# A change to a kernel

A Trainium2 kernel in raw Bass. Each change is traced through the code before it is run; then its result is given, and at the end why.

## The inputs

From the reference program:

~~~python
kernel_name = 'mk_adj_preln_d1_adj_r2_a1190a'
_drawn_inputs = setup_inputs
def setup_inputs(seed: int=0):
    np.random.seed(seed)
    _w = jnp.asarray
    def _rec_inputs():
        import jax
        import jax.numpy as jnp
        _gk = jax.random.key(seed)
        x = -0.0005207 + 1.001 * jax.random.normal(jax.random.fold_in(_gk, 1), (4096, 128), jnp.float32)
        _a = jax.random.bernoulli(jax.random.fold_in(_gk, 2), 0.00195312, (4096, 4096))
        _a = jnp.logical_or(_a, jnp.eye(4096, dtype=bool))
        _af = _a.astype(jnp.float32)
        _af = _af * jax.random.uniform(jax.random.fold_in(_gk, 3), (4096, 4096), jnp.float32, 0.05, 1)
        adj = _af
        return (x, adj)
    x, adj = _rec_inputs()
    def _L0_gnn_setup():
        import jax, jax.numpy as jnp
        import numpy as np
        D_IN = 128
        D_ATTN = 64
        STEPS = 2
        TOP_P = 0.9
        TAU = 1.0
        LN_EPS = 1e-05
        N_NODES = 4096
        def _top_p_attention(X, W1, W2, W3):
            q = X @ W1.T @ W2.T
            k = X @ W3.T
            logits = q @ k.T / TAU
            probs = jax.nn.softmax(logits, axis=-1)
            idx = jnp.argsort(-probs, axis=-1)
            sp = jnp.take_along_axis(probs, idx, axis=-1)
            cs = jnp.cumsum(sp, axis=-1)
            keep_sorted = cs - sp < TOP_P
            rows = jnp.arange(probs.shape[0])[:, None]
            mask = jnp.zeros(probs.shape, dtype=bool).at[rows, idx].set(keep_sorted)
            A = probs * mask
            return A / jnp.maximum(A.sum(-1, keepdims=True), 1e-12)
        key = jax.random.key(seed)
        ks = jax.random.split(key, 8)
        N, d, da, steps = (N_NODES, D_IN, D_ATTN, STEPS)
        X = jax.random.normal(ks[0], (N, d), dtype=jnp.float32)
        S = jax.random.uniform(ks[1], (N, N), dtype=jnp.float32)
        W1 = jax.random.normal(ks[2], (da, d), dtype=jnp.float32) / np.sqrt(d)
        W2 = jax.random.normal(ks[3], (da, da), dtype=jnp.float32) / np.sqrt(da)
        W3 = jax.random.normal(ks[4], (da, d), dtype=jnp.float32) / np.sqrt(d)
        U1 = jax.random.normal(ks[5], (steps, d, d), dtype=jnp.float32) / np.sqrt(d)
        U2 = jax.random.normal(ks[6], (steps, d, d), dtype=jnp.float32) / np.sqrt(d)
        ln_g = jnp.ones((d,), dtype=jnp.float32)
        ln_b = jnp.zeros((d,), dtype=jnp.float32)
        return {'X': X, 'S': S, 'W1': W1, 'W2': W2, 'W3': W3, 'U1': U1, 'U2': U2, 'ln_g': ln_g, 'ln_b': ln_b}
    _L0_gnn_all = _L0_gnn_setup()
    _L0_gnn_in = {k: v for k, v in _L0_gnn_all.items() if k in ('W1', 'W2', 'W3', 'U1', 'U2', 'ln_g', 'ln_b')}
    del _L0_gnn_all
    return {'x': x, 'adj': adj, 'L0_gnn_W1': _L0_gnn_in['W1'], 'L0_gnn_W2': _L0_gnn_in['W2'], 'L0_gnn_W3': _L0_gnn_in['W3'], 'L0_gnn_U1': _L0_gnn_in['U1'], 'L0_gnn_U2': _L0_gnn_in['U2'], 'L0_gnn_ln_g': _L0_gnn_in['ln_g'], 'L0_gnn_ln_b': _L0_gnn_in['ln_b']}
def setup_inputs(seed=0):
    import zlib
    import numpy as np
    out = dict(_drawn_inputs(seed))
    spreads = {'L0_gnn_ln_g': (1.0, 0.2), 'L0_gnn_ln_b': (0.0, 0.1)}
    factors = {}
    for name, (base, spread) in spreads.items():
        noise = np.random.default_rng([zlib.crc32(name.encode()), seed]).standard_normal(out[name].shape)
        drawn = base * np.exp(spread * noise) if base else spread * noise
        out[name] = jnp.asarray(drawn.astype(out[name].dtype))
    for name, factor in factors.items():
        out[name] = (out[name] * factor).astype(out[name].dtype)
    return out
~~~

## The kernel

This version passes the check below. Parts that the changes do not touch are left out, as marked.

~~~python
import math
from contextlib import ExitStack
import concourse.bass as bass
from concourse import mybir
F32 = mybir.dt.float32
BF16 = mybir.dt.bfloat16
I32 = mybir.dt.int32
U8 = mybir.dt.uint8
ALU = mybir.AluOpType
ACT = mybir.ActivationFunctionType
AX = mybir.AxisListType
P = 128
STEPS = 2
TOP_P = 0.9
LN_EPS = 1e-5
BANK = 512
# ... lines 17 to 26 left out
AHEAD_AGAIN = 14.0
SHRINK = 80.0
FEW = 30.0
LOWEST = -60.0
# ... lines 31 to 39 stand in the diff
    PAIRS = NT // 2
    CHUNK = 2 * BANK
    BUFS = 4
    NC = N // CHUNK
    NB = N // BANK
    JC = 4
# ... lines 46 to 54 stand in the diff
        def sb(name, shape, dt=F32):
            return ctx.enter_context(nc.sbuf_tensor(name, shape, dt))
        def sem(name):
            return ctx.enter_context(nc.semaphore(name))
        ps_logits = ctx.enter_context(nc.psum_tensor("ps_logits", [P, 2, CHUNK], F32))
        ps_turn = ctx.enter_context(nc.psum_tensor("ps_turn", [P, 2, BANK], F32))
        ps_att = ctx.enter_context(nc.psum_tensor("ps_att", [P, BANK], F32))
        ps_adj = ctx.enter_context(nc.psum_tensor("ps_adj", [P, BANK], F32))
        xa = sb("xa", [P, NT, D])
        xf = sb("xf", [P, NT, D])
        bufs = sb("bufs", [P, BUFS, N])
        probs_t = sb("probs_t", [P, NT, 2 * P])
        q_ab = sb("q_ab", [P, N], BF16)
        q_ac = sb("q_ac", [P, N], BF16)
# ... lines 69 to 74 stand in the diff
        fin = sb("fin", [P, 2, 2, 2 * D])
        z_base = fin[:, 0, :, D:2 * D]
        z_pair = sb("z_pair", [P, 2, D])
        eye_sb = sb("eye_sb", [P, P])
        root = sb("root", [P, 1])
        wq2 = sb("wq2", [D, 2, DA])
        wk2 = sb("wk2", [D, 2, DA])
        u_eye = sb("u_eye", [D, 2, 2 * D])
        u_last = sb("u_last", [D, 2, D])
# ... lines 84 to 88 left out
        stat = sb("stat", [P, 6, NT])
# ... lines 90 to 92 left out
        gram_half = sb("gram_half", [P, DA])
        key_gram = sb("key_gram", [DA, DA], BF16)
        key_parts = sb("key_parts", [P, NB + 1])
# ... lines 96 to 100 left out
        below = sb("below", [P, N])
        unused = sb("unused", [P, N], U8)
        q_spread = below[0:DA, 0:N // 2].bitcast(BF16)
        w1_sb = below[0:DA, 0:D]
        w2t_sb = below[0:DA, D:D + DA]
        MOST = NT - 2
        z_most = bufs[:, 0, 0:MOST * D].rearrange("p (t d) -> p t d", d=D)
        adj_rows = xf[:].rearrange("p t d -> p (t d)")
        squares = bufs[:, 1, :].rearrange("p (t d) -> p t d", d=D)
        gain = q_ab[:, 0:2 * D].bitcast(F32)
        shift = q_ab[:, 2 * D:4 * D].bitcast(F32)
# ... lines 112 to 126 left out
        row_sum = sb("row_sum", [P, NT])
        minus_one = sb("minus_one", [P, 1])
        minus_half = sb("minus_half", [P, 1])
        def build_tile(tile, tiles=2):
# ... lines 131 to 142 stand in the diff
        xt_ready = sem("xt_ready")
        xt_copied = sem("xt_copied")
# ... lines 145 to 154 stand in the diff
        exp_ready = sem("exp_ready")
        masked = sem("masked")
        kept_ready = sem("kept_ready")
        gram_ready = sem("gram_ready")
# ... lines 159 to 188 left out
        xa_most_loaded = sem("xa_most_loaded")
        xa_last_loaded = sem("xa_last_loaded")
        xf_most_loaded = sem("xf_most_loaded")
        xf_last_loaded = sem("xf_last_loaded")
        dve_seq = sem("dve_seq")
        pool_seq = sem("pool_seq")
        final_loaded = sem("final_loaded")
# ... lines 196 to 199 left out
        norm_parts = ((z_most, MOST, slice(0, MOST)), (z_pair[:], NT - MOST, slice(MOST, NT)))
        block = ctx.enter_context(nc.Block())
        def fill_of_turn(step, t):
            return FILLS * step + NB * t + 2 * max(0, (t - 1) // 2)
        def fill_of_finish(step, p):
            return fill_of_turn(step, min(2 * p + 2, NT - 1)) + NB
# ... lines 206 to 209 left out
        def passes(step, t):
            return PASSES[0] * t if step == 0 else PASSES[0] * NT + PASSES[1] * t
        STORES = 3
        def stored_before(step, p):
# ... lines 214 to 238 stand in the diff
                if step == 0:
                    sp.dma_start(rows(xa_dram, p), fin[:, 0, :, D:2 * D]).then_inc(stored, 16)
                    sp.dma_start(rows(xf_dram, p), fin[:, 1, :, D:2 * D]).then_inc(stored, 16)
            def load_base(p):
                if p > 0:
                    sp.wait_ge(z_ready, PAIRS + p)
                sp.dma_start(z_base, rows(z_dram, p)).then_inc(z_base_loaded, 16)
            for step in range(STEPS):
# ... lines 247 to 254 left out
                    if step == 1:
                        load_base(p)
                if step == 0:
# ... lines 258 to 293 stand in the diff
                        pe.wait_ge(turn_free, FILLS)
# ... lines 295 to 304 stand in the diff
                product(NB * step + NB - 1)
            def gram_of_keys(step):
                pe.wait_ge(gram_copied, step + 1)
                pe.matmul(ps_adj[:, 0:DA], gram[:], wk2[:, 0, :], start=True, stop=True).then_inc(half_ready, 1)
                pe.wait_ge(half_copied, step + 1)
                pe.matmul(ps_adj[0:DA, DA:2 * DA], wk2[:, 0, :], gram_half[:], start=True, stop=True)\
                    .then_inc(key_gram_ready, 1)
            def moments_of(step):
# ... lines 313 to 318 stand in the diff
                              start=True, stop=True).then_inc(spread_ready, 1)
                pe.wait_ge(key_sum_ready, step + 1)
                for t in range(NT):
                    pe.matmul(ps_turn[:, 0, 2 * t:2 * t + 2], q_ab[:, bass.ts(t, P)], key_sum[:], start=True, stop=True)
                pe.wait_ge(spread_used, NB * (step + 1))
                for t in range(NT):
                    mm = pe.matmul(ps_turn[:, 0, 2 * NT + t:2 * NT + t + 1], q_spread[:, bass.ts(t, P)], ones_half[0:DA, :],
                                   start=True, stop=True)
                mm.then_inc(moments_ready, 1)
            def turn_x(step, g):
                n = NB * step + g
                if n >= 2:
                    pe.wait_ge(xt_copied, n - 1)
                for j in range(BANK // P):
                    mm = pe.transpose(ps_turn[:, g % 2, j * P:(j + 1) * P], xa[:, 4 * g + j, :], eye_sb[:])
                mm.then_inc(xt_ready, 1)
            def product(n):
                pe.wait_ge(xt_copied, n + 1)
                if n >= 2:
                    pe.wait_ge(part1_sub, 2 * (n - 1))
                for w, weight in enumerate((wq2, wk2)):
                    mm = pe.matmul(ps_logits[:, n % 2, w * BANK:(w + 1) * BANK], weight[:].rearrange("p a b -> p (a b)"),
                                   x_t[n % 2], start=True, stop=True)
                mm.then_inc(qk_ready, 1)
            def logits_of(step, t, chunks=range(NC)):
                for c in chunks:
                    n = NC * NT * step + NC * t + c
                    if n >= 2:
                        pe.wait_ge(logits_taken, n - 1)
                    for b in range(2):
                        dst = ps_logits[:, c % 2, b * BANK:(b + 1) * BANK]
                        cols = slice((2 * c + b) * BANK, (2 * c + b + 1) * BANK)
                        for m, (q, k) in enumerate(((q_ab, k_ab), (q_ab, k_ba), (q_ac, k_ca))):
                            mm = pe.matmul(dst, q[:, bass.ts(t, P)], k[:, cols], start=(m == 0), stop=(m == 2))
                    mm.then_inc(logits_ready, 1)
            def turn(step, t):
# ... lines 355 to 357 left out
                for f in range(NB):
                    if base + f >= 2:
                        pe.wait_ge(turn_free, base + f - 1)
                    for j in range(BANK // P):
                        blk = BANK // P * f + j
                        mm = pe.transpose(ps_turn[:, f % 2, j * P:(j + 1) * P], bufs[:, buf, blk * P:(blk + 1) * P],
                                          eye_sb[:])
                    mm.then_inc(turn_full, 1)
            def att_product(step, p, tiles):
                if 0 in tiles:
                    pe.wait_ge(turn_free, fill_of_turn(step, 2 * p + 1) + NB)
                    if PAIRS * step + p > 0:
                        pe.wait_ge(att_copied, PAIRS * step + p)
                for j in tiles:
                    mm = pe.matmul(ps_att[:, 0:2 * P], xa[:, j, :], probs_t[:, j, :], start=(j == 0), stop=(j == NT - 1))
                if NT - 1 in tiles:
                    mm.then_inc(att_done, 1)
            def adj_product(step, p, chunks):
                n = PAIRS * step + p
                xf_in = xa if step == 0 else xf
                for c in chunks:
# ... lines 379 to 381 left out
                    for j in range(JC):
                        mm = pe.matmul(ps_adj[:, 0:2 * P], xf_in[:, JC * c + j, :], adj_buf[:, c % AB, j, :],
# ... lines 384 to 387 left out
                for tile in range(2):
                    mm = pe.matmul(ps_adj[:, tile * P:(tile + 1) * P], xf_in[:, 2 * p + tile, :], eye_sb[:], start=False,
                                   stop=(tile == 1), skip_group_check=True)
                mm.then_inc(adj_done, 1)
            def finish(step, p):
# ... lines 393 to 395 left out
                for b, (src, ready) in enumerate(((att_t, att_copied), (adj_out_t, adj_copied))):
                    pe.wait_ge(ready, n + 1)
                    pe.wait_ge(turn_free, base + b - 1)
                    for tile in range(2):
                        mm = pe.matmul(ps_turn[:, b, tile * 2 * D:tile * 2 * D + width], src[:, tile * P:(tile + 1) * P],
                                       (u_eye if step == 0 else u_last)[:, b, :], start=True, stop=True)
                    mm.then_inc(turn_full, 1)
# ... lines 403 to 415 stand in the diff
                    pe.wait_ge(xf_last_loaded, 16)
                for t in range(NT + 1):
                    p, odd = t // 2, t % 2
# ... lines 419 to 421 left out
                    if ahead:
                        logits_of(step, t + 3, range(0, 2))
# ... lines 424 to 427 left out
                    if ahead:
                        logits_of(step, t + 3, range(2, NC))
# ... lines 430 to 437 left out
        def _(act):
            def load_rows(t):
                if t > 0:
                    act.wait_ge(rows_summed, t)
                act.dma_start(adj_rows, adj[t * P:(t + 1) * P, :]).then_inc(rows_loaded, 16)
# ... lines 443 to 479 stand in the diff
                    act.wait_ge(qk_ready, n - 1)
                act.activation(x_t[n % 2], ps_turn[:, n % 2, :], ACT.Copy).then_inc(xt_copied, 1)
            def copy_grams(step):
                act.wait_ge(gram_ready, step + 1)
                act.activation(gram[:], ps_att[:, 0:D], ACT.Copy).then_inc(gram_copied, 1)
                act.wait_ge(half_ready, step + 1)
                act.activation(gram_half[:], ps_adj[:, 0:DA], ACT.Copy).then_inc(half_copied, 1)
                act.wait_ge(key_gram_ready, step + 1)
                act.activation(key_gram[:], ps_adj[0:DA, DA:2 * DA], ACT.Copy).then_inc(key_gram_copied, 1)
            def exp_of(step, t):
                n, buf = NT * step + t, t % BUFS
                act.wait_ge(max_ready, n + 1)
                for half in range(2):
                    cols = slice(half * (N // 2), (half + 1) * (N // 2))
                    act.activation(bufs[:, buf, cols], bufs[:, buf, cols], ACT.Exp, bias=neg_max[:, buf:buf + 1],
                                   accum_out=half_mass[:, buf, half:half + 1]).then_inc(exp_ready, 1)
            def evaluate(step, t):
# ... lines 497 to 503 left out
                act.activation(unused[:], bufs[:, buf, :], ACT.Relu, scale=-1.0, bias=point[:, buf, 0:1],
                               accum_out=raw[:, buf, 0:1]).then_inc(eval_ready, 1)
# ... lines 506 to 508 left out
                act.activation(unused[:], bufs[:, buf, :], ACT.Sign, scale=-1.0, bias=point[:, buf, 0:1],
                               accum_out=raw[:, buf, 1:2]).then_inc(eval_ready, 1)
            def count_again(step, t):
# ... lines 512 to 514 left out
                act.activation(unused[:], bufs[:, buf, :], ACT.Sign, scale=-1.0, bias=point[:, buf, 3:4],
                               accum_out=raw[:, buf, 2:3]).then_inc(eval_ready, 1)
            def take_turned(step, t):
                base, par = fill_of_turn(step, t), t % 2
                for f in range(NB):
                    act.wait_ge(turn_full, base + f + 1)
                    act.activation(probs_t[:, 4 * f:4 * f + 4, par * P:(par + 1) * P],
                                   ps_turn[:, f % 2, :].rearrange("p (j i) -> p j i", i=P),
                                   ACT.Copy).then_inc(turn_free, 1)
            def copy_adj(step, p):
# ... lines 525 to 528 left out
                act.activation(adj_out_t[:], ps_adj[:, 0:2 * P], ACT.Copy).then_inc(adj_copied, 1)
            def copy_att(step, p):
                n = PAIRS * step + p
                act.wait_ge(att_done, n + 1)
                act.activation(att_t[:], ps_att[:, 0:2 * P], ACT.Copy).then_inc(att_copied, 1)
            def take_finished(step, p, b):
# ... lines 535 to 545 left out
                for tile in range(2):
                    last = act.activation(fin[:, b, tile, 0:width], ps_turn[:, b, tile * 2 * D:tile * 2 * D + width],
                                          ACT.Copy, scale=inv[:, bass.ds(2 * p + tile, 1)])
                    last.then_inc(fin_ready, 1)
                act.drain().then_inc(turn_free, 1)
            def square(half):
                act.wait_ge(final_stat, 4 * half + 1)
                z, _, tiles = norm_parts[half]
                act.activation(squares[:, tiles, :], z, ACT.Square).then_inc(final_stat, 1)
            def root(half):
                act.wait_ge(final_stat, 4 * half + 3)
                tiles = norm_parts[half][2]
# ... lines 558 to 570 stand in the diff
                    count_again(step, 0)
                    evaluate(step, 1)
                for t in range(NT):
                    p, odd = t // 2, t % 2
                    if t > 0:
                        if step == 0:
                            load_rows(t)
# ... lines 578 to 584 left out
                    if t + 2 < NT:
                        exp_of(step, t + 2)
# ... lines 587 to 606 left out
        def _(pool):
# ... lines 608 to 612 left out
            def add_z(step, p):
# ... lines 614 to 619 left out
                if step == 0:
                    pool.tensor_tensor(z_pair[:], z_pair[:], xa[:, bass.ts(p, 2), :], ALU.add).then_inc(z_ready, 1)
# ... lines 622 to 625 left out
            def link(ins):
                links[0] += 1
                ins.then_inc(pool_seq, 1)
                pool.wait_ge(pool_seq, links[0])
            def beside(ins):
                links[0] += 1
                ins.then_inc(pool_seq, 1)
# ... lines 633 to 666 left out
            def first_guess(step, t):
# ... lines 668 to 671 left out
                of = slice(t, t + 1)
# ... lines 673 to 690 left out
                link(pool.tensor_scalar(minus_log_n, qi, qi, base[:, of], mul, sub))
                link(pool.tensor_scalar(minus_log_n, minus_log_n, 0.0, None, low))
                pool.sem_inc(density_ready, 1)
            def next_guess(step, t):
# ... lines 695 to 704 left out
                beside(pool.tensor_scalar(few, found, N - FEW, 2.0, ALU.is_gt, mul))
                link(pool.tensor_scalar(found, found, (AHEAD if step == 0 else 0.0) - N / 2.0, 8.0 * N, add, low))
# ... lines 707 to 730 left out
            def last_guess(step, t):
# ... lines 732 to 743 left out
                link(pool.tensor_scalar(move, move, count, 1.0, mul, low))
                link(pool.tensor_scalar(move, move, -0.8, None, high))
                link(pool.tensor_scalar(grown, move, tilt, 1.0, mul, add))
# ... lines 747 to 763 stand in the diff
                first_guess(step, 1)
                if step == 1:
                    last_guess(step, 0)
# ... lines 767 to 782 left out
            pool.wait_ge(final_loaded, 64)
            pool.tensor_tensor(xf[:], xf[:], shift.unsqueeze(1).to_broadcast([P, NT, D]), ALU.add).then_inc(shifted, 1)
        @block.vector
        def _(dve):
            chain = [0]
            def link(ins):
                chain[0] += 1
                ins.then_inc(dve_seq, 1)
                dve.wait_ge(dve_seq, chain[0])
# ... lines 792 to 838 stand in the diff
                    .then_inc(key_sum_ready, 1)
            def spread_moments(step):
                for g in range(NB):
                    n = NB * step + g
                    cols = slice(g * BANK, (g + 1) * BANK)
                    dve.wait_ge(spread_ready, n + 1)
                    dve.tensor_tensor(q_spread[:, cols], (ps_att, ps_adj)[g % 2][0:DA, :], q_ab[0:DA, cols], ALU.mult)\
                        .then_inc(spread_used, 1)
            def take(step, t, c):
                n, buf = NT * step + t, t % BUFS
                dve.wait_ge(logits_ready, NC * n + c + 1)
                if c == 0 and n >= BUFS:
                    last = n - BUFS
                    dve.wait_ge(turn_full, fill_of_turn(last // NT, last % NT) + NB)
                if c == 0 and n > 0:
                    dve.wait_ge(max_ready, n)
                dve.tensor_scalar(bufs[:, buf, c * CHUNK:(c + 1) * CHUNK], ps_logits[:, c % 2, :], 1.0, None,
                                  ALU.mult, ALU.max, accum_out=chunk_max[:, c:c + 1]).then_inc(logits_taken, 1)
            def maximum(step, t):
                n, buf = NT * step + t, t % BUFS
                dve.wait_ge(logits_taken, NC * n + NC)
                dve.tensor_reduce(neg_max[:, buf:buf + 1], chunk_max[:], AX.X, ALU.max, negate=True)\
                    .then_inc(max_ready, 1)
            assert NC == 4
            mul, add, sub, is_lt, is_le, is_ge, is_gt = (ALU.mult, ALU.add, ALU.subtract, ALU.is_lt, ALU.is_le,
# ... lines 864 to 869 left out
            def all_bad(other=lambda: None):
                link(dve.transpose(bad_t[:], bad[:]))
                link(dve.tensor_reduce(bad_any[:, 0:1], bad_t[:], AX.X, ALU.max))
# ... lines 873 to 877 left out
                dve.tensor_reduce(bad_any[0:1, 5:6], bad_any[0:1, 0:4], AX.X, ALU.max).then_inc(dve_seq, 1)
# ... lines 879 to 881 left out
            def window_cut(e, par, between=lambda: None):
                total, top = mass_of[:, par:par + 1], top_of[:, par:par + 1]
                link(dve.scalar_tensor_tensor(out=below[:], in0=e, scalar=top, in1=e, op0=is_le, op1=mul, accum_out=tail))
                link(dve.tensor_scalar(lack, total, TOP_P - 1.0, tail, mul, add))
                width = N // PIECES
# ... lines 887 to 909 left out
                link(dve.scalar_tensor_tensor(out=flags[:], in0=left, scalar=none, in1=right, op0=add, op1=is_ge,
                                              accum_out=bad[:, 0:1]))
# ... lines 912 to 936 left out
            def general_cut(e, par):
# ... lines 938 to 940 left out
                with dve.Fori(0, BISECTIONS) as _i:
                    restart()
                    link(dve.tensor_scalar(mid, low, high, 0.5, add, mul))
                    link(dve.scalar_tensor_tensor(out=below[:], in0=e, scalar=mid, in1=e, op0=is_gt, op1=mul,
                                                  accum_out=mass))
# ... lines 946 to 962 left out
            def search(step, t):
                par = t % BUFS
                e = bufs[:, par, :]
# ... lines 966 to 1003 left out
                dve.scalar_tensor_tensor(out=e, in0=e, scalar=cut_test, in1=e, op0=is_ge, op1=mul,
                                         accum_out=kept[:, t:t + 1]).then_inc(masked, 1)
                if t % 2:
                    pair = slice(t - 1, t + 1)
                    dve.wait_ge(masked, NT * step + t + 1)
                    link(dve.tensor_scalar(kept[:, pair], kept[:, pair], 1e-12, None, ALU.max))
                    dve.reciprocal(kept_inv[:, pair], kept[:, pair]).then_inc(kept_ready, 1)
            def invert_rows(p):
                dve.wait_ge(rows_summed, 2 * p + 2)
                link(dve.tensor_scalar(row_tmp[:], row_sum[:, bass.ts(p, 2)], 1.0, None, ALU.add))
# ... lines 1014 to 1025 stand in the diff
                    invert_rows(PAIRS - 1)
            restart()
            for half, (z, n, tiles) in enumerate(norm_parts):
                def over_rows(v):
                    return v.unsqueeze(2).to_broadcast([P, n, D])
                if half == 0:
                    dve.wait_ge(final_loaded, 64)
                else:
                    dve.wait_ge(z_ready, STEPS * PAIRS)
                link(dve.tensor_reduce(stat[:, 0, tiles], z, AX.X, ALU.add))
                link(dve.tensor_scalar(stat[:, 1, tiles], stat[:, 0, tiles], 1.0 / D, None, ALU.mult))
                dve.tensor_tensor(z, z, over_rows(stat[:, 1, tiles]), ALU.subtract).then_inc(final_stat, 1)
                dve.wait_ge(final_stat, 4 * half + 2)
                link(dve.tensor_reduce(stat[:, 0, tiles], squares[:, tiles, :], AX.X, ALU.add))
                dve.tensor_scalar(stat[:, 2, tiles], stat[:, 0, tiles], 1.0 / D, LN_EPS, ALU.mult, ALU.add)\
                    .then_inc(final_stat, 1)
                link(dve.tensor_tensor(z, z, gain.unsqueeze(1).to_broadcast([P, n, D]), ALU.mult))
                dve.wait_ge(final_stat, 4 * half + 4)
                link(dve.reciprocal(stat[:, 4, tiles], stat[:, 3, tiles]))
                link(dve.tensor_tensor(z, z, over_rows(stat[:, 4, tiles]), ALU.mult))
                if half == 0:
                    dve.wait_ge(shifted, 1)
                dve.tensor_tensor(xf[:, tiles, :], xf[:, tiles, :], z, ALU.add).then_inc(final_ready, 1)
def kernel(x, adj, L0_gnn_W1, L0_gnn_W2, L0_gnn_W3, L0_gnn_U1, L0_gnn_U2, L0_gnn_ln_g, L0_gnn_ln_b):
    import numpy as np
# ... lines 1051 to 1060 stand in the diff
        "u1_t": np.ascontiguousarray(np.asarray(L0_gnn_U1).transpose(0, 2, 1)),
        "u2_t": np.ascontiguousarray(np.asarray(L0_gnn_U2).transpose(0, 2, 1)),
        "ln_g": np.ascontiguousarray(L0_gnn_ln_g),
        "ln_b": np.ascontiguousarray(L0_gnn_ln_b),
# ... lines 1065 to 1071 stand in the diff
~~~

## The check

Each version is built for the chip and then run in the instruction-level simulator with its race detector on. The run must end, and the outputs must be finite and agree with the reference within bounds. A version can fail by a data race, a semaphore race, a deadlock, NaN or inf, wrong values, a read of memory that it has not written, or a refusal by the build. The simulator fills memory that was never written with NaN and refuses most reads of bytes that still belong to an earlier tile. The race detector takes semaphore waits and drains, with what follows from them, as order. Queue order serves between TensorE's matmuls and transposes, except in the row-tile case below; on another engine it does not order a compute instruction's write after an earlier compute instruction's read, whatever the distance. It also counts as data races, when nothing orders them, two engines on one PSUM bank and 32-partition quadrant, reads included; two matmuls from different row tiles of one tiling mode into one bank and quadrant; and two Pool instructions in which different Q7 cores both read or both write the same 16 partitions, the cores being counted from each operand's start partition. A wait on an engine's compute instruction covers its earlier compute instructions. Most reads of SBUF or PSUM bytes last written under another tensor's name are refused, padding included.

## Change 1, to the kernel above

~~~diff
--- before.py
+++ after.py
@@ -31,9 +31,9 @@
 PIECES = 16
 ROUNDS = 5
 def program(nc, x, adj, adj_t, w1, w2_t, w3_t, u1_t, u2_t, ln_g, ln_b, eye, out):
-    N, D = x.shape
+    _, NT, D = x.shape
+    N = NT * P
     DA = w1.shape[0]
-    NT = N // P
     LN2 = math.log(2.0)
     LOG_SCALE, LOG_SHIFT = LN2 * 2.0 ** -23, (0.043 - 127) * LN2
     LOG_NODES = math.log(N / math.sqrt(2 * math.pi))
@@ -46,9 +46,9 @@
     AB = 4
     AC = NT // JC
     FILLS = NT * NB + 2 * PAIRS
-    xa_dram = nc.dram_tensor("xa_next", [N, D], F32, kind="Internal").ap()
-    xf_dram = nc.dram_tensor("xf_next", [N, D], F32, kind="Internal").ap()
-    z_dram = nc.dram_tensor("z_sum", [N, D], F32, kind="Internal").ap()
+    xa_dram = nc.dram_tensor("xa_next", [P, NT, D], F32, kind="Internal").ap()
+    xf_dram = nc.dram_tensor("xf_next", [P, NT, D], F32, kind="Internal").ap()
+    z_dram = nc.dram_tensor("z_sum", [P, NT, D], F32, kind="Internal").ap()
     def tiled(ap):
         return ap.rearrange("(t p) d -> p t d", p=P)
     with ExitStack() as ctx:
@@ -69,6 +69,7 @@
         k_ab = sb("k_ab", [P, N], BF16)
         k_ba = sb("k_ba", [P, N], BF16)
         k_ca = sb("k_ca", [P, N], BF16)
+        warm = sb("warm", [P, 1])
         adj_buf = sb("adj_buf", [P, AB, JC, 2 * P])
         att_t = sb("att_t", [P, 2 * P])
         adj_out_t = sb("adj_out_t", [P, 2 * P])
@@ -131,12 +132,17 @@
             return probs_t[:, tile:tile + tiles, :].rearrange("p a b -> p (a b)")
         x_t = [build_tile(2 * i) for i in range(2)]
         rest = [[build_tile(4 + 4 * i + 2 * w) for w in range(2)] for i in range(2)]
-        part = [[[build_tile(12 + 6 * i + 3 * w + m, 1).bitcast(BF16) for m in range(3)] for w in range(2)]
-                for i in range(2)]
-        loaded_x = sem("loaded_x")
+        G = BANK // P
+        lo, hi = slice(0, DA), slice(DA, 2 * DA)
+        first = (q_ac, k_ca)
+        loaded_x = [sem(f"loaded_x{g}") for g in range(NB)]
         loaded_w = sem("loaded_w")
+        loaded_u = sem("loaded_u")
+        centred = sem("centred")
+        squared = sem("squared")
+        var_ready = sem("var_ready")
+        rooted = sem("rooted")
         normed = sem("normed")
-        squared = sem("squared")
         consts = sem("consts")
         wq_ready = sem("wq_ready")
         w_ready = sem("w_ready")
@@ -145,10 +151,9 @@
         qk_ready = sem("qk_ready")
         part1_ready = sem("part1_ready")
         part1_sub = sem("part1_sub")
-        qk_split = sem("qk_split")
+        part2_ready = sem("part2_ready")
         part3_ready = sem("part3_ready")
-        k_ba_placed = sem("k_ba_placed")
-        k_ca_placed = sem("k_ca_placed")
+        placed = sem("placed")
         logits_ready = sem("logits_ready")
         logits_taken = sem("logits_taken")
         max_ready = sem("max_ready")
@@ -214,25 +219,21 @@
             return 16 * (STORES * p if step == 0 else STORES * PAIRS + p)
         @block.sync
         def _(sp):
-            sp.dma_start(xa[:], tiled(x)).then_inc(loaded_x, 16)
-            sp.dma_start(eye_sb[:], eye).then_inc(loaded_w, 16)
-            sp.dma_start(w1_sb, w1).then_inc(loaded_w, 16)
-            sp.dma_start(w2t_sb, w2_t).then_inc(loaded_w, 16)
-            for half in range(2):
-                sp.dma_start(wk2[:, half, :], w3_t).then_inc(loaded_w, 16)
+            for g in range(NB):
+                sp.dma_start(xa[:, bass.ts(g, G), :], x[:, bass.ts(g, G), :]).then_inc(loaded_x[g], 16)
             for b, u_t in enumerate((u2_t, u1_t)):
-                sp.dma_start(u_eye[:, b, 0:D], u_t[0]).then_inc(loaded_w, 16)
-                sp.dma_start(u_eye[:, b, D:2 * D], eye).then_inc(loaded_w, 16)
-                sp.dma_start(u_last[:, b, :], u_t[1]).then_inc(loaded_w, 16)
+                sp.dma_start(u_eye[:, b, 0:D], u_t[0]).then_inc(loaded_u, 16)
+                sp.dma_start(u_eye[:, b, D:2 * D], eye).then_inc(loaded_u, 16)
+                sp.dma_start(u_last[:, b, :], u_t[1]).then_inc(loaded_u, 16)
             def load_adj(step, p, chunks):
                 n = AC * (PAIRS * step + p)
                 for c in chunks:
-                    src = adj_t[c * JC * P:(c + 1) * JC * P, bass.ts(p, 2 * P)].rearrange("(j q) i -> q j i", q=P)
+                    src = adj_t[p, :, bass.ts(c, JC), :]
                     if n + c >= AB:
                         sp.wait_ge(adj_used, n - AB + c + 1)
                     sp.dma_start(adj_buf[:, c % AB], src).then_inc(adj_loaded[c % AB], 16)
             def rows(ap, p):
-                return tiled(ap)[:, bass.ts(p, 2), :]
+                return ap[:, bass.ts(p, 2), :]
             def store(step, p):
                 sp.wait_ge(z_ready, PAIRS * step + p + 1)
                 sp.dma_start(rows(z_dram, p), z_pair[:]).then_inc(stored, 16)
@@ -258,36 +259,37 @@
                     load_adj(1, 0, range(AB))
                     sp.wait_ge(stored, stored_before(0, PAIRS - 1))
                     sp.wait_ge(rows_summed, NT)
-                    sp.dma_start(xf[:, 0:MOST, :], tiled(xf_dram)[:, 0:MOST, :]).then_inc(xf_most_loaded, 16)
+                    sp.dma_start(xf[:, 0:MOST, :], xf_dram[:, 0:MOST, :]).then_inc(xf_most_loaded, 16)
                     sp.wait_ge(att_done, PAIRS)
-                    sp.dma_start(xa[:, 0:MOST, :], tiled(xa_dram)[:, 0:MOST, :]).then_inc(xa_most_loaded, 16)
+                    sp.dma_start(xa[:, 0:MOST, :], xa_dram[:, 0:MOST, :]).then_inc(xa_most_loaded, 16)
                     store(0, PAIRS - 1)
                     sp.wait_ge(stored, stored_before(1, 0))
-                    sp.dma_start(xa[:, MOST:NT, :], tiled(xa_dram)[:, MOST:NT, :]).then_inc(xa_last_loaded, 16)
-                    sp.dma_start(xf[:, MOST:NT, :], tiled(xf_dram)[:, MOST:NT, :]).then_inc(xf_last_loaded, 16)
+                    sp.dma_start(xa[:, MOST:NT, :], xa_dram[:, MOST:NT, :]).then_inc(xa_last_loaded, 16)
+                    sp.dma_start(xf[:, MOST:NT, :], xf_dram[:, MOST:NT, :]).then_inc(xf_last_loaded, 16)
             sp.wait_ge(adj_done, STEPS * PAIRS)
-            sp.dma_start(xf[:], tiled(x)).then_inc(final_loaded, 16)
+            sp.dma_start(xf[:], x).then_inc(final_loaded, 16)
             sp.wait_ge(logits_ready, STEPS * NT * NC)
             sp.dma_start(gain, ln_g.unsqueeze(0).to_broadcast([P, D])).then_inc(final_loaded, 16)
             sp.dma_start(shift, ln_b.unsqueeze(0).to_broadcast([P, D])).then_inc(final_loaded, 16)
             sp.wait_ge(turn_full, fill_of_turn(1, NT - BUFS) + NB)
             sp.wait_ge(stored, stored_before(1, PAIRS - 1))
-            sp.dma_start(z_most, tiled(z_dram)[:, 0:MOST, :]).then_inc(final_loaded, 16)
+            sp.dma_start(z_most, z_dram[:, 0:MOST, :]).then_inc(final_loaded, 16)
             for half, tiles in enumerate((slice(0, MOST), slice(MOST, NT))):
                 sp.wait_ge(final_ready, half + 1)
                 sp.dma_start(tiled(out)[:, tiles, :], xf[:, tiles, :]).then_inc(out_stored, 16)
             sp.wait_ge(out_stored, 32)
         @block.tensor
         def _(pe):
-            pe.wait_ge(loaded_w, 16 * 11)
+            pe.wait_ge(loaded_w, 16 * 5)
             for half in range(2):
                 mm = pe.matmul(ps_att[:, half * DA:(half + 1) * DA], w1_sb, w2t_sb, start=True, stop=True)
             mm.then_inc(wq_ready, 1)
             def build_qk(step):
                 for g in range(NB):
                     n = NB * step + g
+                    if step == 0:
+                        pe.wait_ge(normed, g + 1)
                     if step == 0 and g == 0:
-                        pe.wait_ge(normed, 1)
                         pe.wait_ge(w_ready, 1)
                     if step == 1 and g == 0:
                         pe.wait_ge(xa_most_loaded, 16)
@@ -295,10 +297,10 @@
                     if step == 1 and g == NB - 1:
                         pe.wait_ge(xa_last_loaded, 16)
                     turn_x(step, g)
-                    for j in range(BANK // P):
-                        rows = xa[:, 4 * g + j, :]
+                    for j in range(G):
+                        rows = xa[:, G * g + j, :]
                         mm = pe.matmul(ps_att[:, 0:D], rows, rows, start=(g == 0 and j == 0),
-                                       stop=(g == NB - 1 and j == BANK // P - 1))
+                                       stop=(g == NB - 1 and j == G - 1))
                     if g > 0:
                         product(n - 1)
                 mm.then_inc(gram_ready, 1)
@@ -313,6 +315,7 @@
                 pe.wait_ge(key_gram_copied, step + 1)
                 for g in range(NB):
                     n = NB * step + g
+                    pe.wait_ge(placed, n + 1)
                     if g >= 2:
                         pe.wait_ge(spread_used, n - 1)
                     pe.matmul((ps_att, ps_adj)[g % 2][0:DA, :], key_gram[:], q_ab[0:DA, g * BANK:(g + 1) * BANK],
@@ -403,13 +406,14 @@
             for step in range(STEPS):
                 build_qk(step)
                 gram_of_keys(step)
-                pe.wait_ge(qk_split, NB * (step + 1))
-                pe.wait_ge(k_ca_placed, NB * (step + 1))
-                pe.wait_ge(k_ba_placed, NB * (step + 1))
-                logits_of(step, 0)
                 moments_of(step)
-                logits_of(step, 1)
+                pe.wait_ge(part2_ready, 3 * NB * (step + 1))
+                pe.wait_ge(part3_ready, 2 * NB * (step + 1))
+                for t in range(2):
+                    logits_of(step, t)
                 logits_of(step, 2)
+                if step == 0:
+                    pe.wait_ge(loaded_u, 16 * 6)
                 pe.wait_ge(moments_copied, step + 1)
                 if step == 1:
                     pe.wait_ge(xf_most_loaded, 16)
@@ -443,37 +447,51 @@
             def sum_rows(t):
                 act.wait_ge(rows_loaded, 16 * (t + 1))
                 act.activation(adj_rows, adj_rows, ACT.Copy, accum_out=row_sum[:, t:t + 1]).then_inc(rows_summed, 1)
-            load_rows(0)
-            act.wait_ge(squared, 1)
-            act.activation(bufs[:, 0, :], xa[:].rearrange("p t d -> p (t d)"), ACT.Square).then_inc(squared, 1)
-            act.wait_ge(squared, 3)
-            act.activation(stat[:, 3, :], stat[:, 2, :], ACT.Sqrt).then_inc(squared, 1)
-            act.wait_ge(wq_ready, 1)
-            act.activation(wq2[:].rearrange("p a b -> p (a b)"), ps_att[:, 0:2 * DA], ACT.Copy).then_inc(w_ready, 1)
+            act.dma_start(eye_sb[:], eye).then_inc(loaded_w, 16)
+            act.dma_start(w1_sb, w1).then_inc(loaded_w, 16)
+            act.dma_start(w2t_sb, w2_t).then_inc(loaded_w, 16)
+            for half in range(2):
+                act.dma_start(wk2[:, half, :], w3_t).then_inc(loaded_w, 16)
+            def square_x(g):
+                act.wait_ge(centred, g + 1)
+                act.activation(bufs[:, 0, bass.ts(g, BANK)], xa[:, bass.ts(g, G), :].rearrange("p t d -> p (t d)"),
+                               ACT.Square).then_inc(squared, 1)
+            def root_x(g):
+                act.wait_ge(var_ready, g + 1)
+                act.activation(stat[:, 3, bass.ts(g, G)], stat[:, 2, bass.ts(g, G)], ACT.Sqrt).then_inc(rooted, 1)
             def build_qk(step):
-                first, end = NB * step, NB * (step + 1)
-                lo, hi = slice(0, DA), slice(DA, 2 * DA)
-                take_x(first)
-                for n in range(first, end):
+                start, end = NB * step, NB * (step + 1)
+                if step == 0:
+                    square_x(0)
+                    square_x(1)
+                    root_x(0)
+                    square_x(2)
+                    root_x(1)
+                    act.wait_ge(wq_ready, 1)
+                    act.activation(wq2[:].rearrange("p a b -> p (a b)"), ps_att[:, 0:2 * DA], ACT.Copy).then_inc(w_ready, 1)
+                take_x(start)
+                if step == 0:
+                    square_x(3)
+                    root_x(2)
+                    load_rows(0)
+                for n in range(start, end):
+                    g, i = n - start, n % 2
+                    cols = bass.ts(g, BANK)
+                    act.wait_ge(qk_ready, n + 1)
+                    for w in range(2):
+                        act.activation(first[w][:, cols], ps_logits[:, i, w * BANK:(w + 1) * BANK], ACT.Copy,
+                                       accum_out=key_parts[:, g:g + 1] if w else None).then_inc(part1_ready, 1)
                     if n + 1 < end:
                         take_x(n + 1)
-                    i = n % 2
-                    act.wait_ge(qk_ready, n + 1)
-                    if n >= 2:
-                        act.wait_ge(qk_split, n - 1)
-                        act.wait_ge(k_ca_placed, n - 1)
-                        act.wait_ge(k_ba_placed, n - 1)
-                    for w in range(2):
-                        act.activation(part[i][w][0], ps_logits[:, i, w * BANK:(w + 1) * BANK], ACT.Copy,
-                                       accum_out=key_parts[:, n - first:n - first + 1] if w else None)\
-                            .then_inc(part1_ready, 1)
-                    for w in range(2):
-                        act.wait_ge(part1_sub, 2 * n + w + 1)
-                        act.activation(part[i][w][1], rest[i][w], ACT.Copy).then_inc(part1_ready, 1)
-                    act.wait_ge(part1_ready, 4 * n + 4)
-                    cols = slice((n - first) * BANK, (n - first + 1) * BANK)
-                    act.activation(k_ba[lo, cols], part[i][1][1][lo, :], ACT.Copy)
-                    act.activation(k_ba[hi, cols], part[i][1][0][hi, :], ACT.Copy).then_inc(k_ba_placed, 1)
+                    act.wait_ge(part1_sub, 2 * n + 1)
+                    act.activation(q_ab[hi, cols], rest[i][0][hi, :], ACT.Copy).then_inc(part2_ready, 1)
+                    act.wait_ge(part1_sub, 2 * n + 2)
+                    act.activation(k_ab[hi, cols], rest[i][1][hi, :], ACT.Copy).then_inc(part2_ready, 1)
+                    act.activation(k_ba[lo, cols], rest[i][1][lo, :], ACT.Copy).then_inc(part2_ready, 1)
+                    if step == 0 and g + 4 < NB:
+                        square_x(g + 4)
+                    if step == 0 and g + 3 < NB:
+                        root_x(g + 3)
             def take_x(n):
                 act.wait_ge(xt_ready, n + 1)
                 if n >= 2:
@@ -558,13 +576,10 @@
                 act.activation(stat[:, 3, tiles], stat[:, 2, tiles], ACT.Sqrt).then_inc(final_stat, 1)
             for step in range(STEPS):
                 build_qk(step)
-                act.wait_ge(qk_split, NB * (step + 1))
-                act.wait_ge(k_ca_placed, NB * (step + 1))
-                act.wait_ge(k_ba_placed, NB * (step + 1))
                 copy_grams(step)
-                exp_of(step, 0)
                 act.wait_ge(moments_ready, step + 1)
                 act.activation(moment[:], ps_turn[:, 0, 0:3 * NT], ACT.Copy).then_inc(moments_copied, 1)
+                exp_of(step, 0)
                 exp_of(step, 1)
                 evaluate(step, 0)
                 if step == 1:
@@ -747,17 +762,16 @@
                 link(pool.tensor_scalar(grown, grown, move, 1.0, mul, add))
                 link(pool.tensor_scalar(top_of[:, par:par + 1], grown, second, few, mul, high))
                 pool.sem_inc(guess_ready, 1)
-            def place_k(step):
-                lo, hi = slice(0, DA), slice(DA, 2 * DA)
+            def place_parts(step):
                 for g in range(NB):
                     n = NB * step + g
-                    cols = slice(g * BANK, (g + 1) * BANK)
-                    parts = part[n % 2][1]
-                    pool.wait_ge(part3_ready, n + 1)
-                    pool.tensor_copy(k_ca[lo, cols], parts[2][lo, :])
-                    pool.tensor_copy(k_ca[hi, cols], parts[0][hi, :]).then_inc(k_ca_placed, 1)
+                    cols = bass.ts(g, BANK)
+                    pool.wait_ge(part1_ready, 2 * n + 1)
+                    pool.tensor_copy(q_ab[lo, cols], q_ac[lo, cols])
+                    pool.wait_ge(part1_ready, 2 * n + 2)
+                    pool.tensor_copy(k_ba[hi, cols], k_ca[hi, cols]).then_inc(placed, 1)
             for step in range(STEPS):
-                place_k(step)
+                place_parts(step)
                 prepare(step)
                 first_guess(step, 0)
                 next_guess(step, 0)
@@ -792,47 +806,62 @@
             def restart():
                 dve.sem_clear(dve_seq)
                 chain[0] = 0
-            def spread(v):
-                return v.unsqueeze(2).to_broadcast([P, NT, D])
-            dve.wait_ge(loaded_x, 16)
             link(dve.memset(bad[:], 0.0))
             link(dve.memset(window_sum[:, 0:1], 0.0))
             link(dve.memset(tests[:, 0:1], 0.0))
-            link(dve.tensor_reduce(stat[:, 0, :], xa[:], AX.X, ALU.add))
-            link(dve.tensor_scalar(stat[:, 1, :], stat[:, 0, :], 1.0 / D, None, ALU.mult))
-            dve.tensor_tensor(xa[:], xa[:], spread(stat[:, 1, :]), ALU.subtract).then_inc(squared, 1)
-            dve.wait_ge(squared, 2)
-            link(dve.tensor_reduce(stat[:, 0, :], bufs[:, 0, :].rearrange("p (t d) -> p t d", d=D), AX.X, ALU.add))
-            dve.tensor_scalar(stat[:, 2, :], stat[:, 0, :], 1.0 / D, LN_EPS, ALU.mult, ALU.add).then_inc(squared, 1)
-            dve.wait_ge(squared, 4)
-            link(dve.reciprocal(stat[:, 4, :], stat[:, 3, :]))
-            link(dve.tensor_tensor(xa[:], xa[:], spread(stat[:, 4, :]), ALU.mult))
-            dve.tensor_scalar(xa[:], xa[:], 0.0, None, ALU.max).then_inc(normed, 1)
+            def over_rows_of(g, row):
+                return stat[:, row, bass.ts(g, G)].unsqueeze(2).to_broadcast([P, G, D])
+            def centre_x(g):
+                x_g, of = xa[:, bass.ts(g, G), :], bass.ts(g, G)
+                dve.wait_ge(loaded_x[g], 16)
+                link(dve.tensor_reduce(stat[:, 0, of], x_g, AX.X, ALU.add))
+                link(dve.tensor_scalar(stat[:, 1, of], stat[:, 0, of], 1.0 / D, None, ALU.mult))
+                dve.tensor_tensor(x_g, x_g, over_rows_of(g, 1), ALU.subtract).then_inc(centred, 1)
+            def variance_of(g):
+                of = bass.ts(g, G)
+                dve.wait_ge(squared, g + 1)
+                link(dve.tensor_reduce(stat[:, 0, of], bufs[:, 0, bass.ts(g, BANK)].rearrange("p (t d) -> p t d", d=D),
+                                       AX.X, ALU.add))
+                dve.tensor_scalar(stat[:, 2, of], stat[:, 0, of], 1.0 / D, LN_EPS, ALU.mult, ALU.add).then_inc(var_ready, 1)
+            def norm_x(g):
+                x_g, of = xa[:, bass.ts(g, G), :], bass.ts(g, G)
+                dve.wait_ge(rooted, g + 1)
+                link(dve.reciprocal(stat[:, 4, of], stat[:, 3, of]))
+                dve.scalar_tensor_tensor(out=x_g, in0=x_g, scalar=0.0, in1=over_rows_of(g, 4), op0=ALU.max, op1=ALU.mult)\
+                    .then_inc(normed, 1)
             def build_qk(step):
-                lo, hi = slice(0, DA), slice(DA, 2 * DA)
+                if step == 0:
+                    centre_x(0)
+                    centre_x(1)
+                    variance_of(0)
+                    centre_x(2)
+                    norm_x(0)
+                    variance_of(1)
+                    centre_x(3)
+                    norm_x(1)
+                    variance_of(2)
                 for g in range(NB):
                     n = NB * step + g
                     i = n % 2
-                    cols = slice(g * BANK, (g + 1) * BANK)
+                    cols = bass.ts(g, BANK)
                     for w in range(2):
-                        dve.wait_ge(part1_ready, 4 * n + w + 1)
-                        dve.tensor_tensor(rest[i][w], ps_logits[:, i, w * BANK:(w + 1) * BANK], part[i][w][0],
+                        dve.wait_ge(part1_ready, 2 * n + w + 1)
+                        dve.tensor_tensor(rest[i][w], ps_logits[:, i, w * BANK:(w + 1) * BANK], first[w][:, cols],
                                           ALU.subtract).then_inc(part1_sub, 1)
-                    for w in (1, 0):
-                        if w == 1:
-                            dve.tensor_copy(q_ab[lo, cols], part[i][0][0][lo, :])
-                            dve.tensor_copy(q_ac[lo, cols], part[i][0][0][lo, :])
-                            dve.tensor_copy(k_ab[lo, cols], part[i][1][0][lo, :])
-                        dve.wait_ge(part1_ready, 4 * n + 2 + w + 1)
-                        ins = dve.tensor_tensor(part[i][w][2], rest[i][w], part[i][w][1], ALU.subtract)
-                        if w == 1:
-                            ins.then_inc(part3_ready, 1)
-                            dve.tensor_copy(k_ab[hi, cols], part[i][1][1][hi, :])
-                        else:
-                            link(ins)
-                            dve.tensor_copy(q_ab[hi, cols], part[i][0][1][hi, :])
-                            dve.tensor_copy(q_ac[hi, cols], part[i][0][2][hi, :]).then_inc(qk_split, 1)
-                dve.wait_ge(part1_ready, 4 * NB * (step + 1))
+                    dve.tensor_copy(k_ab[lo, cols], k_ca[lo, cols])
+                    if step == 0 and g + 4 < NB:
+                        centre_x(g + 4)
+                    if step == 0 and g + 3 < NB:
+                        variance_of(g + 3)
+                    if step == 0 and g + 2 < NB:
+                        norm_x(g + 2)
+                    dve.wait_ge(part2_ready, 3 * n + 1)
+                    dve.tensor_tensor(q_ac[hi, cols], rest[i][0][hi, :], q_ab[hi, cols], ALU.subtract)\
+                        .then_inc(part3_ready, 1)
+                    dve.wait_ge(part2_ready, 3 * n + 3)
+                    dve.tensor_tensor(k_ca[lo, cols], rest[i][1][lo, :], k_ba[lo, cols], ALU.subtract)\
+                        .then_inc(part3_ready, 1)
+                dve.wait_ge(part1_ready, 2 * NB * (step + 1))
                 link(dve.tensor_reduce(key_parts[:, NB:NB + 1], key_parts[:, 0:NB], AX.X, ALU.add))
                 link(dve.tensor_copy(key_sum[:, 0:1], key_parts[:, NB:NB + 1]))
                 dve.tensor_tensor(key_sum[:, 1:2], key_parts[:, NB:NB + 1], key_sum[:, 0:1], ALU.subtract)\
@@ -1014,12 +1043,11 @@
                 dve.reciprocal(row_inv[:, bass.ts(p, 2)], row_tmp[:]).then_inc(row_inv_ready, 1)
             for step in range(STEPS):
                 build_qk(step)
+                spread_moments(step)
                 for t in range(3):
                     for c in range(NC):
                         take(step, t, c)
                     maximum(step, t)
-                    if t == 0:
-                        spread_moments(step)
                 for t in range(NT):
                     search(step, t)
                 if step == 0:
@@ -1051,10 +1079,11 @@
     import concourse.bacc as bacc
     from concourse.bass_utils import run_bass_kernel_spmd as run
     nc = bacc.Bacc("TRN2", target_bir_lowering=False, num_devices=1, dynamic_dma_scratch_size=1024)
+    n = x.shape[0]
     arrays = {
-        "x": np.ascontiguousarray(x),
+        "x": np.ascontiguousarray(np.asarray(x).reshape(n // P, P, -1).transpose(1, 0, 2)),
         "adj": np.ascontiguousarray(adj),
-        "adj_t": np.ascontiguousarray(np.asarray(adj).T),
+        "adj_t": np.ascontiguousarray(np.asarray(adj).reshape(n // (2 * P), 2 * P, n // P, P).transpose(0, 3, 2, 1)),
         "w1": np.ascontiguousarray(L0_gnn_W1),
         "w2_t": np.ascontiguousarray(np.asarray(L0_gnn_W2).T),
         "w3_t": np.ascontiguousarray(np.asarray(L0_gnn_W3).T),
@@ -1065,7 +1094,7 @@
         "eye": np.eye(P, dtype=np.float32),
     }
     args = [nc.dram_tensor(n, a.shape, F32, kind="ExternalInput").ap() for n, a in arrays.items()]
-    out = nc.dram_tensor("out", arrays["x"].shape, F32, kind="ExternalOutput").ap()
+    out = nc.dram_tensor("out", x.shape, F32, kind="ExternalOutput").ap()
     program(nc, *args, out)
     r = run(nc, [arrays], core_ids=[0])
     return r.results[0]["out"]
~~~

### Trace

1. Hunks in order.
 - Shapes: `_, NT, D = x.shape`, so NT=32, N=4096. DRAM scratches become [P, NT, D].
 - New `warm` [P,1].
 - `part` goes. `G`=4, `lo`, `hi`, `first = (q_ac, k_ca)`, a `loaded_x` per group, and `loaded_u`, `centred`, `squared`, `var_ready`, `rooted`, `part2_ready` and `placed` arrive.
 - Sync: x in 8 pieces, u tensors on `loaded_u`, new `adj_t` indexing, untiled scratch reads.
 - PE: `loaded_w` 80, `normed` per group, `placed` in `moments_of`, moments before logits.
 - ACT: weight loads, pipelined squares and roots, first parts straight into `q_ac`/`k_ca`, second parts into `q_ab[hi]`, `k_ab[hi]`, `k_ba[lo]`.
 - Pool: `place_parts` copies `q_ab[lo]`, `k_ba[hi]`.
 - DVE: grouped layer norm, subtractions, `k_ab[lo]` copy, third parts in place.
 - Host: x and adj rearranged.

2. Host layout. x becomes [q, t, d] from row t*128+q, the tile arrangement that `tiled(x)` gave. For adj, reshape(16,256,32,128).transpose(0,3,2,1) puts adj[256p+i, 128j+q] at [p,q,j,i]. The load `adj_t[p, :, bass.ts(c, JC), :]` gives [128,4,256], the same elements as before. `out` keeps [4096,128] and is written through `tiled(out)`. The scratches are written and read with the same untiled form. Consistent.

3. `warm` has no reader in the printed lines and costs 4 bytes a partition before padding. Nothing follows from it.

4. Loads. `loaded_w` counts eye, w1, w2 and two of w3: 5*16=80, matching the PE wait. `loaded_u` counts six DMAs: 96, matching `16 * 6`, reached before `u_eye` is used in `finish`. Each x group has its own semaphore, so partial completions cannot mix.

5. Could the layer-norm pipeline deadlock? DVE order: centre 0, 1, variance 0, centre 2, norm 0, variance 1, centre 3, norm 1, variance 2. ACT order: square 0, 1, root 0, square 2, root 1, wq copy, take_x(0), square 3, root 2. Variance 0 needs `squared`>=1, root 0 needs `var_ready`>=1, norm 0 needs `rooted`>=1, take_x(0) needs `normed`>=1 through PE. Variance 2 needs square 2, already issued. Trip g=0: DVE runs centre 4, variance 3 (square 3 is done), norm 2 (root 2 is done). ACT ends the trip with square 4 and root 3. PE product(0) stands behind turn_x(1), needing `normed`>=2, available. At g=5, norm 7 needs root 7, which ACT issued at its g=4 end; that needs variance 7, issued by DVE at g=4. The last trips need none. No cycle.

6. Numerics: centring, then `max(x,0)*inv`; inv is positive, so it equals relu after scaling. `q_ac` gets a on all partitions, then c on hi; `k_ca` gets a, then c on lo; `q_ab`=(a,b), `k_ab`=(a,b), `k_ba`=(b,a). The halves agree with the former placement.

7. PSUM banks in the split. ACT reads bank w, then DVE waits `part1_ready` >= 2n+w+1 before reading the same bank. PE product(n) waits `part1_sub` >= 2(n-1), both subtractions of n-2. No two engines meet on a bank. `rest[i]` is rewritten at n+2 by DVE; its ACT readers finish before `part2_ready` 3n+3, which DVE waited for. Its DVE readers at n, the third-part subtractions, are considered below.

8. Is the in-place write of `q_ac[hi]` ordered after its reads? Reader: the w=0 subtraction on DVE, `part1_sub` 2n+1. ACT waits that, writes `q_ab[hi]`, raises `part2_ready` to 3n+1, and DVE waits for it. The loop closes through ACT. Pool reads only `q_ac[lo]`, on disjoint partitions.

9. Is the write of `k_ca[lo]` ordered after its reads? The w=1 subtraction is covered by `part1_sub` 2n+2, then ACT, then `part2_ready` 3n+3. A second reader exists: `dve.tensor_copy(k_ab[lo, cols], k_ca[lo, cols])`, issued after that subtraction, with no increment of its own. A wait on `part1_sub` 2n+2 covers DVE only up to the subtraction, not this later copy.
 Trips g=0 to 5 of step 0 contain `norm_x(g+2)`, whose `link(dve.reciprocal...)` waits on a later DVE instruction and covers the copy. Trip g=6 has n=6: 6+4, 6+3 and 6+2 all fail `< NB`, so no link is run. The sequence is copy (reads `k_ca[lo, 3072:3584]`), wait `part2_ready`>=19, write `q_ac[hi]`, wait `part2_ready`>=21, write `k_ca[lo, 3072:3584]`.

10. Could ACT's path to 21 contain something behind the copy? ACT at n=6 waits qk_ready 7, xt_ready 8 (PE turn_x(7), needing `normed` 8, raised in DVE trip 5) and `part1_sub` 13 and 14. All of these DVE events precede the copy. The `q_ac[hi]` result raises `part3_ready`, which DVE never waits on. So nothing orders the copy's read before the write to the same bytes. The check states that queue order outside TensorE does not order a compute instruction's write after an earlier compute instruction's read. The same holds at g=7 and for every g of step 1.

11. The `rest` readers: the third-part subtraction of n reads `rest[i][1][lo]`, and trip n+2 writes `rest[i]`. In step 1 the path from it would need a wait reaching DVE. At n+2, DVE waits `part1_ready` 2n+5; ACT's product chain depends on `part1_sub` 2(n+1), raised by trip n+1's subtractions, which DVE issued after trip n's third parts. That covers them.

12. Rest of the order. `key_sum_ready` comes after DVE's `part2_ready` waits, so PE's moments read complete `q_ab`; `placed` covers Pool. `spread_moments` before `take` matches PE's order. No deadlock shows there.

13. The forecast is the unordered read and write of `k_ca[lo]` on VectorE, first at g=6 of step 0. The values would likely still be right in queue order, but the race detector does not take that order. Nothing found comes before it.

Verdict before the run: it fails with a data race (chance of passing: 7 in 100).

### Result

The version failed with a data race.

~~~text
RaceCondition: Single-core race (core 0)
WRITE(k_ca) without proper synchronization with prior op READ(k_ca) which is DVE instruction #92, but this WRITE is only synchronized with DVE instructions through #91.
Prior Instruction I-16301 : DVE TensorCopy out=[dt.bfloat16@k_ab_set+3072:[[4096, 64], [1, 512]]] in=[dt.bfloat16@k_ca_set+3072:[[4096, 64], [1, 512]]] 
Current Instruction I-16305 : DVE TensorTensor wait:S[part2_ready]>=21 out=[dt.bfloat16@k_ca_set+3072:[[4096, 64], [1, 512]]] in=[dt.float32@probs_t_set+1536:[[8192, 64], [1, 512]], dt.bfloat16@k_ba_set+3072:[[4096, 64], [1, 512]]] op=AluOpType.subtract  update:S[part3_ready]++1
~~~

## Trying a fix

Step 9 found this fault. READ(k_ca), DVE instruction #92, is the `k_ab[lo, cols]` copy at offset 3072, trip g=6; the WRITE behind `part2_ready` >= 21 is the third part. Its order reaches only #91. The copy needs its own completed wait in every trip.

~~~diff
--- before.py
+++ after.py
@@ -849,5 +849,5 @@
                         dve.tensor_tensor(rest[i][w], ps_logits[:, i, w * BANK:(w + 1) * BANK], first[w][:, cols],
                                           ALU.subtract).then_inc(part1_sub, 1)
-                    dve.tensor_copy(k_ab[lo, cols], k_ca[lo, cols])
+                    link(dve.tensor_copy(k_ab[lo, cols], k_ca[lo, cols]))
                     if step == 0 and g + 4 < NB:
                         centre_x(g + 4)
~~~

`link` raises `dve_seq` on the copy and waits for the new count, so both g=6 and g=7 of step 0 and all eight trips of step 1 are covered before `k_ca[lo, cols]` is rewritten. The `chain` counter follows the eight added increments per step, and the copy waits on nothing after itself, so no cycle arises. The other in-place and `rest` writes are ordered through VectorE's waits on ScalarE. A hidden fault in Pool or left-out lines is the remaining risk. Chance of passing: 85 in 100.

The patched version passed the check.

The pass confirms that the missing order on the copy was the fault the check met, and that none it refuses was hidden; the patched version was not run on a chip. `link` cures it with a real wait. The sentence before the patch that the copy needs its own wait in every trip claims too much: in trips 0 to 5 of step 0 the `link` inside `norm_x` already orders the copy before the write, so the new wait is needed only in trips 6 and 7 of step 0 and in every trip of step 1. A separate count, waited for just before the `k_ca[lo, cols]` write, would also do.

## Why change 1 failed

The deciding rule is the check's: queue order outside TensorE does not order a compute instruction's write after an earlier compute instruction's read. The first kernel copied `k_ab[lo, cols]` from `part[i][1][0]`, while Pool wrote `k_ca`, so this pair did not exist. The Trainium skill's TensorE page calls VectorE strict FIFO, and its VectorE page measures stale reads after writes; harm from this write after a read is not settled, and not run.

The trace in hindsight. The forecast was right, with the right pair. Steps 9 and 10 decided it. Step 11 is false in its reason: `part1_sub` 2(n+1) is not "raised by trip n+1's subtractions"; that count is reached by trip n's own, which precede trip n's third parts. What orders `rest` is ACT's wait for 2n+4 in trip n+1, issued before ACT's first part of n+2 raises `part1_ready` to 2n+5, so its conclusion stands. Step 1 lists `squared` among the arrivals, but the first kernel already had that semaphore and the diff only moves its line; nothing rests on it. The patched version's pass supports the steps that found no deadlock, no PSUM conflict and sound values in the simulator.

To carry over. When a change makes an engine other than TensorE overwrite bytes that an earlier compute instruction on the same engine reads, check that a drain stands between them, or that a wait before the write leads back, directly or through other engines, to an increment on that reader or on a later compute instruction of its engine. Check it in every trip, including the last ones where optional work with its own waits drops out.
